# A change to a kernel

A Trainium2 kernel in raw Bass. Each change is traced through the code before it is run; then its result is given, and at the end why.

## The inputs

From the reference program:

~~~python
kernel_name = 'mk_prb_d2_jaxref_r8_84cf0d'
~~~

The reference program's inputs, by name, type and shape:

~~~text
L0_attn_x: float32 [8, 256, 128]
L0_attn_Wq: float32 [128, 128]
L0_attn_Wk: float32 [128, 128]
L0_attn_Wv: float32 [128, 128]
L0_attn_Wo: float32 [128, 128]
L0_attn_bo: float32 [128]
L0_attn_planes_T: float32 [8, 32]
L0_attn_protos_T: float32 [4, 16]
L0_attn_logit_temp: float32 []
L0_ffn_router_w: float32 [128, 8]
L0_ffn_router_b: float32 [8]
L0_ffn_w1: float32 [8, 128, 1024]
L0_ffn_b1: float32 [8, 1024]
L0_ffn_w2: float32 [8, 512, 128]
L0_ffn_b2: float32 [8, 128]
L1_attn_W_q: float32 [128, 128]
L1_attn_W_k: float32 [128, 128]
L1_attn_W_v: float32 [128, 128]
L1_attn_W_b: float32 [128, 4]
L1_attn_conv_w_q: float32 [128, 4]
L1_attn_conv_w_k: float32 [128, 4]
L1_attn_conv_w_v: float32 [128, 4]
L1_attn_fir_short_w: float32 [4, 32, 3]
L1_attn_fir_long_w: float32 [4, 32, 31]
L1_attn_W_fuse1: float32 [512, 256]
L1_attn_b_fuse1: float32 [256]
L1_attn_W_fuse2: float32 [256, 16]
L1_attn_b_fuse2: float32 [16]
L1_attn_others_log_tau: float32 [4]
L1_attn_norm_w: float32 [32]
L1_attn_W_o: float32 [128, 128]
L1_ffn_router_kernel_DE: float32 [128, 8]
L1_ffn_kernel_gating_EDF: float32 [8, 128, 256]
L1_ffn_kernel_up_EDF: float32 [8, 128, 256]
L1_ffn_kernel_down_EFD: float32 [8, 256, 128]
~~~

## The kernel

This version passes the check below. Parts that the changes do not touch are left out, as marked.

~~~python
import numpy as np
import concourse.bass as bass
from concourse import mybir
from contextlib import ExitStack
F32 = mybir.dt.float32
BF16 = mybir.dt.bfloat16
I32 = mybir.dt.int32
ALU = mybir.AluOpType
ACT = mybir.ActivationFunctionType
AX = mybir.AxisListType.X
NT = 16
NB = 8
T = 2048
EPS = 1e-5
NTL = (23, 39)
NPO = 14
ISQ8 = 1.0 / float(np.sqrt(np.float32(8.0)))
class Waits:
# ... lines 19 to 21 left out
    def wait_ge(self, event, more=None):
        sem, value = event if more is None else (event, more)
        if value > self.past.get(id(sem), 0):
            self.past[id(sem)] = value
            self.e.wait_ge(sem, value)
    def wait_all(self, events):
        for event in events:
            self.wait_ge(event)
class Count:
    def __init__(self, sem):
        self.sem = sem
        self.n = 0
    def after(self, instruction):
        instruction.then_inc(self.sem, 1)
        self.n += 1
        return (self.sem, self.n)
# ... lines 38 to 40 left out
class Fills:
# ... lines 42 to 45 left out
        self.of, self.before = {}, {}
# ... lines 47 to 50 left out
        self.before[step] = {self.holder[b]: 0 for b in banks if self.holder[b] is not None}
        for b in banks:
            self.holder[b] = step
    def bank(self, step):
        return self.of[step][0]
    def free(self, step):
        return [self.empty(s) for s in self.before[step]]
    def full(self, step):
        k, n = self.of[step]
        return (self.filled[k], n)
    def empty(self, step):
        k, n = self.of[step]
        return (self.drained[k], n)
# ... lines 64 to 83 left out
def order_one():
# ... lines 85 to 131 left out
    return attn[:lo] + merged([attn[lo:hi], ffn]) + [("weights1",)] + [("back0", n) for n in range(NT)] + last
class Pool:
    def __init__(self, units):
        self.units = {u: -1 for u in units}
    def take(self, at, until, n):
        order = sorted(self.units, key=lambda u: (max(self.units[u], -1), u))[:n]
        assert all(self.units[u] < at for u in order), (at, self.units)
        for u in order:
            self.units[u] = until
# ... lines 141 to 152 stand in the diff
    belows = [("bi", 0), ("bi", 1), ("bo", 0), ("bi", 2), ("bo", 1), ("bi", 3), ("bo", 2), ("bo", 3)]
    rec = [(k, n, u) for n in range(8) for k in ("r0", "r1", "r2") for u in range(2)]
    A += grams + [("din",)] + subs + [("dout",)] + belows + rec
    gs = [[("ga", m), ("hid", m, 0), ("hid", m, 1), ("lg", m), ("pr", m), ("cb", m), ("nm", m)] for m in range(4)]
    fin = [[("fin", u, c) for c in range(2)] for u in range(2)]
    for m, at in enumerate((16, 31, 36)):
        a = A.index(rec[at]) + 1
        A[a:a + 11] = merged([A[a:a + 11], gs[m] + (fin[0] if m == 1 else [])])
    last = gs[3] + fin[1]
# ... lines 162 to 168 stand in the diff
    lo, hi = A.index(("kb",)) + 1, A.index(rec[27])
    weights = {"gr": 0.5, "sub": 1.0, "bi": 0.5, "bo": 0.5, "r0": 0.5, "r1": 0.5, "r2": 0.5}
    backs = [("back1", i) for i in range(2 * NT)]
    return A[:lo] + weighted(A[lo:hi], lambda s: weights.get(s[0], 0), ffn) + merged([A[hi:] + last, backs])
def plan_banks(psum, one, two):
# ... lines 174 to 177 left out
    at = {s: i for i, s in enumerate(one)}
    wide, single = Pool([(0, 1), (2, 3), (4, 5)]), Pool([(6,), (7,)])
    def small(step, s):
# ... lines 181 to 186 left out
        elif s[0] in ("lmm", "sc", "pair"):
# ... lines 188 to 193 left out
        elif s[0] in ("kv", "q", "bucket", "turn", "mt", "av", "half", "h0"):
# ... lines 195 to 203 left out
        elif s[0] in ("ln1", "ds"):
# ... lines 205 to 215 left out
        elif s[0] in ("pj", "gr", "hid", "lg", "fin", "h1"):
            psum.plan(s, ring % 3)
            ring += 1
        elif s[0] in ("bi", "bo", "r1") or (s[0] == "r0" and s[1]):
# ... lines 220 to 230 left out
        elif s[0] in ("t1", "y1"):
            psum.plan(s, psum.bank(("g1", s[1])))
def build(nc, io, out):
    ctx = ExitStack()
    with ctx:
        def sem(name):
            return ctx.enter_context(nc.semaphore(name))
        def sb(name, shape, dt=F32):
            return ctx.enter_context(nc.sbuf_tensor(name, shape, dt))
        ONE, TWO = order_one(), order_two()
        ps = ctx.enter_context(nc.psum_tensor("ps", [128, 4096], F32))
        psum = Fills([sem(f"filled{i}") for i in range(8)], [sem(f"drained{i}") for i in range(8)])
        plan_banks(psum, ONE, TWO)
        def bank(step):
            return ps[:, 512 * psum.bank(step):512 * psum.bank(step) + 512]
        def unit(step):
            return ps[:, 512 * psum.bank(step):512 * psum.bank(step) + 1024]
        def s_full(step):
            return psum.filled[psum.bank(step)]
# ... lines 250 to 256 stand in the diff
        wdesc, jio, rm, thr, low = cst[:, 80:88], cst[:, 88:128], cst[:, 128:256], cst[:, 260:276], cst[:, 276:277]
        onesb = sb("onesb", [128, 128], BF16)
# ... lines 259 to 265 stand in the diff
        cursor, scur = [0], [0]
        def take(n):
            a = cursor[0]
            cursor[0] += n
            assert cursor[0] <= BIGN, cursor
            return BIG[:, a:a + n]
# ... lines 272 to 284 stand in the diff
        wf2 = take(256).rearrange("p (k n) -> p k n", k=2)
        wo1 = take(128)
# ... lines 287 to 297 left out
        wqT, wkv, wkN, woT = take(128), take(256), take(128), take(128)
        BPl, PB, PBd = take(512), take(512), take(128)
        WqP = take(256).rearrange("p (u n) -> p u n", u=2)
# ... lines 301 to 319 left out
        XN0 = EX[:, 2048:4096].rearrange("p (n d) -> p n d", n=NT)
        cursor[0] = shared
        WGUf, WDNf = take(8 * 512), take(8 * 2 * 128)
        WGU = WGUf.rearrange("p (e n) -> p e n", e=8)
# ... lines 324 to 329 stand in the diff
        KNh = take(2048)
        LT = take(2048)
# ... lines 332 to 334 left out
        FS, FL, DEL = take(2048), take(2048), take(2048)
        cursor[0] = early
# ... lines 337 to 344 stand in the diff
        HID = take(4096).rearrange("p (m t) -> p m t", m=2)
        LGt = take(2048)
# ... lines 347 to 350 left out
        st6 = tiny(96).rearrange("p (n k) -> p n k", n=NT)
        mv = tiny(32).rearrange("p (n k) -> p n k", n=NT)
        rs, isc, mhalf = tiny(16), tiny(2), tiny(4)
        lg, oh, oh2, oh1, ex8 = (tiny(128).rearrange("p (n e) -> p n e", n=NT) for _ in range(5))
        l2 = oh
# ... lines 356 to 363 left out
        S = KV1[:, 0:256].rearrange("p (b k) -> p b k", b=8)
# ... lines 365 to 370 left out
        def fv(a):
            return a.rearrange("p (b t) -> p b t", b=8)
        def b4(a):
            return a.rearrange("p (b k) -> p b k", b=4)
        def bc_last(ap, n):
            return ap.rearrange("p (n o) -> p n o", o=1).to_broadcast([128, ap.shape[1], n])
        def bc_mid(ap, n):
# ... lines 378 to 383 stand in the diff
            return c4(a)[:, :, 2 * m:2 * m + 2, :]
        en = lambda a: a.rearrange("p (e n) -> p n e", e=8)
        e3 = lambda a: a.rearrange("p (e n) -> p e n", e=8)
        Dm = DEL.rearrange("p (g i j) -> p g i j", g=2, i=32)
        TTv, DDv, Mv = v3(TT), v3(DEL), v3(TMP)
        LGv = v3(LGt).rearrange("p (b n) k -> p b n k", b=8)
        XSd, YSd = [io["xs0"], io["xs1"]], [io["ys0"], io["ys1"]]
# ... lines 391 to 394 left out
        def blocks(i, w):
            v = DEL[:, 32 * i:32 * i + 1]
# ... lines 397 to 403 stand in the diff
        SCAT_ALL = [16 * 16, 16 * 32]
        d_xs = [sem(f"d_xs{k}") for k in range(4)]
        d_ys = [sem(f"d_ys{k}") for k in range(3)]
        d_ga = [sem(f"d_ga{k}") for k in range(4)]
        d_back = [sem(f"d_back{b}") for b in range(NB)]
        d_out = sem("d_out")
        def ys_stored(n):
            return [(d_ys[k], 16 * ((n - k + 2) // 3)) for k in range(3)]
        pool_made, pb_ready = sem("pool_made"), sem("pb_ready")
        ZERO, ONES, B120, UT, BV1, WQP0, WQP, MPAD0 = 1, 3, 4, 5, 7, 8, 9, 10
        moments_ready, rstd_ready, xn_ready = sem("moments_ready"), sem("rstd_ready"), sem("xn_ready")
        isc_ready = sem("isc_ready")
        oh_ready, pos_ready, ex_ready = sem("oh_ready"), sem("pos_ready"), sem("ex_ready")
        bias_ready = sem("bias_ready")
        exp_done, rz_ready, p_ready = sem("exp_done"), sem("rz_ready"), sem("p_ready")
        bz_ready, m_ready, sel_ready = sem("bz_ready"), sem("m_ready"), sem("sel_ready")
# ... lines 420 to 426 stand in the diff
        beta_tanh, beta_ready, vb_ready, kb_ready, kq_ready = (sem(n) for n in ("beta_tanh", "beta_ready", "vb_ready", "kb_ready", "kq_ready"))
        dd_ready, m_zero, r0_ready = sem("dd_ready"), sem("m_zero"), sem("r0_ready")
        gather_ready, gate_v, gate_tanh, gate_exp, gate_ready = (sem(n) for n in ("gather_ready", "gate_v", "gate_tanh", "gate_exp", "gate_ready"))
        skip_done, sum_ready, square_ready, var_ready, rms_ready, ot_ready = (sem(n) for n in ("skip_done", "sum_ready", "square_ready", "var_ready", "rms_ready", "ot_ready"))
        steps_v, tanh1_ready = sem("steps_v"), sem("tanh1_ready")
        block = ctx.enter_context(nc.Block())
        @block.sync
        def _(e):
            w = Waits(e)
            xf = io["x"].rearrange("(n p) d -> p n d", p=128)
# ... lines 437 to 445 left out
            w.wait_ge(d_w0, W0_ALL)
            e.dma_start(W1.rearrange("p (e n) -> p e n", e=8), io["w1"].rearrange("e p n -> p e n")).then_inc(d_w1, 16)
            e.dma_start(b12f, io["b12"]).then_inc(d_w1, 16)
# ... lines 449 to 455 stand in the diff
            e.dma_start(bf2h, io["bf2"]).then_inc(d_w3, 16)
            e.dma_start(lth, io["lt"]).then_inc(d_w3, 16)
            e.dma_start(rk1, io["rk1"]).then_inc(d_w3, 16)
            e.dma_start(wf1, io["wf1"].rearrange("(k p) n -> p k n", p=128)).then_inc(d_w3, 16)
            e.dma_start(bf1, io["bf1"]).then_inc(d_w3, 16)
            e.dma_start(wf2, io["wf2"].rearrange("(k p) n -> p k n", p=128)).then_inc(d_w3, 16)
            e.dma_start(wo1, io["wo1"]).then_inc(d_w3, 16)
# ... lines 463 to 473 left out
            for s in ONE:
                if s[0] == "x0":
                    fetch(0, s[1])
                elif s[0] == "y0":
# ... lines 478 to 483 stand in the diff
            for s in TWO:
# ... lines 485 to 495 left out
        def _(e):
            w = Waits(e)
            reg = {}
            def layernorm(name, c, base):
                step = (name, c)
                for j in range(4):
                    w.wait_ge(xn_ready, base + 4 * c + j + 1)
                    if j == 0:
                        w.wait_ge(d_c, C_ALL)
                        w.wait_all(psum.free(step))
                    src = (XN1 if base else XN0)[:, 4 * c + j, :]
                    t = e.transpose(bank(step)[:, 128 * j:128 * j + 128], src, ident[:, :])
                t.then_inc(s_full(step), 1)
            def router(L, weights, name, chunks):
                step = ("rt", L)
                for c in chunks:
                    if c == 0:
# ... lines 513 to 519 stand in the diff
                step = ("ds", L)
                w.wait_ge(pool_made, UT)
                w.wait_all(psum.free(step))
                w.wait_ge(oh_ready, L + 1)
# ... lines 524 to 529 stand in the diff
                    router(0, rw, "ln0", (c - 1,))
            router(0, rw, "ln0", (3,))
            step = ("wp",)
            w.wait_all(psum.free(step))
            e.matmul(bank(step)[:, :], wkN, BPl, start=True, stop=True).then_inc(s_full(step), 1)
            def sorted_in(step, J):
                w.wait_ge(d_xs[J % 4], 16 * (J // 4 + 1))
                w.wait_all(psum.free(step))
                e.transpose(bank(step)[:, 0:128], XS[J % 4], ident[:, :]).then_inc(s_full(step), 1)
            for s in ONE:
                k = s[0]
                if k == "proj":
                    b = s[1]
                    w.wait_ge(psum.empty(("wp",)))
                    for gg in range(2):
                        step = s + (gg,)
                        w.wait_all(psum.free(step))
# ... lines 547 to 566 stand in the diff
                    for v in range(2):
                        w.wait_all(psum.free(s + (v,)))
                    for g in range(4):
                        w.wait_ge(psum.empty(("proj", b, g // 2)))
                        for q in range(4):
# ... lines 572 to 574 left out
                            if g == 3 and q % 2:
                                t.then_inc(s_full(step), 1)
                elif k == "bucket":
# ... lines 578 to 580 left out
                    w.wait_all(psum.free(s))
# ... lines 582 to 587 left out
                    t.then_inc(s_full(s), 1)
                elif k == "turn":
                    w.wait_ge(psum.empty(("bucket", s[1])))
                    w.wait_all(psum.free(s))
                    for f in range(4):
                        t = e.transpose(bank(s)[:, 128 * f:128 * f + 128], EVb[:, 128 * f:128 * f + 128], ident[:, :])
                    t.then_inc(s_full(s), 1)
# ... lines 595 to 674 left out
                elif k == "t0":
                    j = s[1]
                    w.wait_ge(psum.empty(("f0a", j)))
                    w.wait_all(psum.free(s))
                    for i in range(4):
                        t = e.transpose(bank(s)[:, 128 * i:128 * i + 128], SS[j % 2][:, 128 * i:128 * i + 128], ident[:, :])
                    t.then_inc(s_full(s), 1)
                elif k == "y0":
                    j = s[1]
                    w.wait_ge(psum.empty(("t0", j)))
                    w.wait_all(psum.free(s))
# ... lines 686 to 688 left out
                    e.matmul(bank(s)[:, 0:128], ohT[:, j:j + 1].to_broadcast([128, 128]), b12[:, 1024:1152],
                             start=False, stop=True).then_inc(s_full(s), 1)
# ... lines 691 to 694 left out
                elif k == "rt":
                    w.wait_ge(d_w3, W3_ALL)
                    router(1, rk1, "ln1", (s[2],))
            def products(step, u, parts, n):
                for b in range(4):
                    for h in range(4):
                        r = slice(32 * h, 32 * h + 32)
                        for k, (lhs, rhs) in enumerate(parts):
                            t = e.matmul(bank(step)[r, 32 * b:32 * b + 32], c4(lhs)[r, 4 * u + b, n, :], rhs[r, 4 * u + b, :],
                                         start=(k == 0), stop=(k == len(parts) - 1))
                t.then_inc(s_full(step), 1)
            for s in TWO:
                k = s[0]
                if k == "ds":
# ... lines 709 to 721 stand in the diff
                    w.wait_all(psum.free(s))
                    for c in range(8):
# ... lines 724 to 727 left out
                    t.then_inc(s_full(s), 1)
                elif k == "bi":
                    g = s[1]
                    w.wait_ge(dd_ready, 1)
                    w.wait_all(psum.free(s))
# ... lines 733 to 737 left out
                    t.then_inc(s_full(s), 1)
                elif k == "bo":
                    g = s[1]
                    w.wait_ge(psum.empty(("bi", g)))
                    w.wait_all(psum.free(s))
# ... lines 743 to 746 left out
                    t.then_inc(s_full(s), 1)
                elif k == "r0":
                    _, n, u = s
                    if n:
                        w.wait_ge(psum.empty(("rs", n - 1, u)))
                        w.wait_all(psum.free(s))
                        products(s, u, [(kbT, S)], n)
                elif k == "r1":
# ... lines 755 to 760 left out
                    w.wait_all(psum.free(s))
                    products(s, u, [(TT, Rr)], n)
                elif k == "r2":
                    _, n, u = s
                    w.wait_ge(psum.empty(("r1", n, u)))
                    if n < 7:
                        step = ("rs", n, u)
                        w.wait_all(psum.free(step))
                        products(step, u, [(KNh, Ur)], n)
                    step = ("ro", n, u)
                    w.wait_all(psum.free(step))
                    products(step, u, ([(qnT, S)] if n else []) + [(LT, Ur)], n)
                elif k == "hid":
                    _, m, j = s
                    w.wait_ge(fs_ready, 1)
# ... lines 776 to 783 stand in the diff
                    w.wait_all(psum.free(s))
                    for j in range(2):
                        w.wait_ge(psum.empty(("hid", m, j)))
                        t = e.matmul(bank(s)[:, :], wf2[:, j, :], part(HID[:, j, :], m), start=(j == 0), stop=(j == 1))
                    t.then_inc(s_full(s), 1)
                elif k == "fin":
                    _, u, c = s
                    w.wait_ge(ot_ready, 2 * u + 2)
                    w.wait_ge(scaled_ready, 1)
                    w.wait_all(psum.free(s))
# ... lines 794 to 796 left out
                    t.then_inc(s_full(s), 1)
                elif k == "h1":
                    sorted_in(s, NTL[0] + s[1])
                elif k == "g1":
                    j = s[1]
                    w.wait_ge(ex_ready, 2)
                    w.wait_ge(d_w2, W2_ALL)
                    w.wait_ge(psum.empty(("h1", j)))
                    w.wait_all(psum.free(s))
                    reg[j] = e.value_load(exi[0:1, j:j + 1], min_val=0, max_val=7)
                    e.matmul(bank(s)[:, :], XsT[(NTL[0] + j) % 2], WGUf[:, bass.ds(reg[j] * 512, 512)], start=True, stop=True).then_inc(s_full(s), 1)
                elif k == "t1":
                    j = s[1]
                    w.wait_all(psum.free(s))
                    for i in range(2):
                        t = e.transpose(bank(s)[:, 128 * i:128 * i + 128], SS[(NTL[0] + j) % 2][:, 128 * i:128 * i + 128], ident[:, :])
                    t.then_inc(s_full(s), 1)
# ... lines 814 to 821 left out
        def _(e):
# ... lines 823 to 825 left out
            def settle():
                w.wait_ge(own.last)
            def to_heads(dst, src):
                return e.transpose(dst, src)
# ... lines 830 to 938 left out
            for s in ONE:
# ... lines 940 to 1048 left out
                elif k == "g0":
# ... lines 1050 to 1054 left out
                    e.scalar_tensor_tensor(SS[j % 2], TH2[j % 2], 1.0, bank(step)[:, :], ALU.add, ALU.mult).then_inc(s_empty(step), 1)
# ... lines 1056 to 1064 left out
                    normalise(XN1, c)
                seen.add(s)
# ... lines 1067 to 1073 stand in the diff
            e.tensor_copy(lg, bank(step)[:, 0:128].rearrange("p (n e) -> p n e", n=NT)).then_inc(s_empty(step), 1)
            w.wait_ge(psum.empty(step))
            first_max(lg, mx8, oh1)
            own.after(e.scalar_tensor_tensor(l2, oh1, -1e30, lg, ALU.mult, ALU.add))
            settle()
            first_max(l2, m2, oh2)
            count(1, [oh1, oh2])
            fl_last = [(fir0_ready, 2), (fir0_ready, 2)]
            hv = [slice(0, 4), slice(4, 8)]
            for s in TWO:
                k = s[0]
                if k == "ds":
# ... lines 1086 to 1097 left out
                    own.after(e.tensor_scalar(z2[:, 48:64], z2[:, 32:48], 1.0, None, ALU.add))
                    settle()
# ... lines 1100 to 1129 stand in the diff
                    w.wait_ge(ssq_ready, 3 * x + 2)
                    e.tensor_scalar(ssq, ssq, 1e-6, None, ALU.add).then_inc(ssq_ready, 1)
                    w.wait_ge(rnorm_ready, x + 1)
                    own.after(e.reciprocal(rn, rn))
                    settle()
# ... lines 1135 to 1141 stand in the diff
                    for j in range(1, 3):
                        t = e.scalar_tensor_tensor(fv(FS), VP[:, :, 28 + j:284 + j], fs_w[:, j:j + 1], fv(FS), ALU.mult, ALU.add)
# ... lines 1144 to 1148 left out
                elif k == "fd":
                    _, j, u = s
                    o = fv(FL)[:, 4 * u:4 * u + 4, :]
                    w.wait_ge(fl_last[u])
                    fl_last[u] = own.after(e.scalar_tensor_tensor(o, VP[:, 4 * u:4 * u + 4, j:j + 256], fl_w[:, j:j + 1], o, ALU.mult, ALU.add))
                elif k == "fj":
                    w.wait_ge(acc_done, 2 * (NPO - 1))
                    w.wait_ge(fl_last[0])
                    w.wait_ge(fl_last[1])
                    e.tensor_tensor(FL, FL, ACC, ALU.add).then_inc(fl_ready, 1)
                elif k == "beta":
                    for c in range(4):
                        step = ("beta", c)
                        w.wait_ge(psum.full(step))
                        to_heads(TMP[:, 512 * c:512 * c + 512], bank(step)[:, :]).then_inc(s_empty(step), 1)
# ... lines 1164 to 1166 left out
                elif k == "kb":
                    w.wait_ge(norm_ready, 1)
                    to_heads(knT, KNh).then_inc(kq_ready, 1)
                    w.wait_ge(kb_ready, 1)
                    to_heads(kbT, KBh).then_inc(kq_ready, 1)
# ... lines 1172 to 1280 left out
                elif k == "cb":
                    m = s[1]
                    lv = gate_views(m)[0]
                    fs, fl, dl, vh = part4(FSh, m), part4(FLh, m), part4(DEL, m), part4(Vh, m)
# ... lines 1285 to 1329 left out
                elif k == "g1":
# ... lines 1331 to 1338 left out
                    e.tensor_tensor(ss[:, 0:256], th[:, 256:512], bank(s)[:, 256:512], ALU.mult).then_inc(s_empty(s), 1)
# ... lines 1340 to 1346 left out
        def _(e):
            w = Waits(e)
            e.dma_start(ident[:, :], io["ident"]).then_inc(d_c, 16)
            e.dma_start(cst[:, 0:408], io["cst"]).then_inc(d_c, 16)
            e.dma_start(misc[:, 0:32], io["misc"]).then_inc(d_wa, 16)
            e.dma_start(rw, io["rw"]).then_inc(d_wa, 16)
            e.dma_start(wkN, io["wkN"]).then_inc(d_wa, 16)
            e.dma_start(BPl, io["BPl"]).then_inc(d_wa, 16)
            e.dma_start(PB, io["PB"]).then_inc(d_wa, 16)
            e.dma_start(wqT, io["wqT"]).then_inc(d_w0, 16)
            e.dma_start(wkv, io["wkv"]).then_inc(d_w0, 16)
            e.dma_start(woT, io["woT"]).then_inc(d_w0, 16)
            e.dma_start(bo_b, io["bo"]).then_inc(d_w0, 16)
            for c in range(4):
                sl = slice(4 * c, 4 * c + 4)
                w.wait_ge(moments_ready, c + 1)
# ... lines 1363 to 1369 stand in the diff
                    j = J - 2
                    w.wait_ge(psum.full(("f0g", j) if j < NTL[0] else ("g1", j - NTL[0])))
                e.activation(XsT[J % 2], bank(s)[:, 0:128], ACT.Copy).then_inc(s_empty(s), 1)
            for c in range(4):
                transposed(("ln0", c), c)
            w.wait_ge(d_wa, WA_ALL)
# ... lines 1376 to 1378 left out
            e.activation(Wproj.rearrange("p (g q n) -> p q g n", g=4, q=4), bank(step).rearrange("p (q g n) -> p q g n", q=4, g=4), ACT.Copy).then_inc(s_empty(step), 1)
            for s in ONE:
                k = s[0]
                if k == "proj":
                    b = s[1]
                    for gg in range(2):
# ... lines 1385 to 1388 left out
                        e.activation(TH[:, 2 * gg:2 * gg + 2, :], bank(step)[:, :].rearrange("p (g t) -> p g t", g=2), ACT.Tanh).then_inc(s_empty(step), 1)
                elif k == "kv":
                    w.wait_ge(psum.full(s))
                    e.activation(KV[:, 2 * s[1]:2 * s[1] + 2, :], bank(s).rearrange("p (n c) -> p n c", n=2), ACT.Copy).then_inc(s_empty(s), 1)
# ... lines 1393 to 1428 left out
                elif k == "norm":
# ... lines 1430 to 1432 left out
                    e.activation(ATT, bank(s)[:, 0:256], ACT.Copy).then_inc(s_empty(s), 1)
                elif k == "h0":
                    sorted_in(s, s[1])
                elif k == "g0":
# ... lines 1437 to 1441 left out
                    e.activation(TH2[j % 2], bank(step)[:, :], ACT.Tanh, scale=0.5).then_inc(s_empty(step), 1)
                elif k == "t0":
# ... lines 1444 to 1447 left out
                    e.activation(ST[j % 2], bank(s)[:, :], ACT.Copy, scale=0.5).then_inc(s_empty(s), 1)
                elif k == "ln1":
                    transposed(s, s[1])
            w.wait_ge(d_w3, W3_ALL)
            e.activation(itau, lth, ACT.Exp).then_inc(itau_exp, 1)
            hv = [slice(0, 4), slice(4, 8)]
            npt = 0
            for s in TWO:
                k = s[0]
                if k == "ds":
# ... lines 1458 to 1461 left out
                    w.wait_ge(mixing_v, 3)
# ... lines 1463 to 1492 stand in the diff
                    for u in range(2):
                        h = slice(1024 * u, 1024 * u + 1024)
                        w.wait_ge(heads_ready, 2 * x + u + 1)
                        e.activation(TMP[:, h], dst[:, h], ACT.Square).then_inc(sq_ready, 1)
# ... lines 1497 to 1503 stand in the diff
                    _, j, u = s
                    half = slice(4 * u, 4 * u + 4)
                    src = VP[:, half, j:j + 256]
                    if j == 31 - NPO:
                        w.wait_ge(heads_ready, 4)
                        e.activation(fv(ACC)[:, half, :], src, ACT.Copy, scale=fl_w[:, j:j + 1]).then_inc(pt_ready, 1)
                    else:
                        w.wait_ge(acc_done, npt - 3)
                        e.activation(PT[npt % 4].rearrange("p (b t) -> p b t", b=4), src, ACT.Copy, scale=fl_w[:, j:j + 1]).then_inc(pt_ready, 1)
                        npt += 1
                elif k == "beta":
# ... lines 1515 to 1517 left out
                    e.activation(be, v3(TMP)[:, :, 0], ACT.Tanh, scale=0.5).then_inc(beta_tanh, 1)
                elif k == "bi":
# ... lines 1520 to 1522 left out
                    e.activation(Mv[:, 16 * g:16 * g + 16, 0:16], bank(s)[:, 0:256].rearrange("p (c k) -> p c k", k=16),
                                 ACT.Copy, scale=low).then_inc(s_empty(s), 1)
                elif k == "r2":
# ... lines 1526 to 1529 left out
                    e.activation(c4(DEL)[:, 4 * u:4 * u + 4, n, :], b4(bank(step)[:, 0:128]), ACT.Copy).then_inc(s_empty(step), 1)
                elif k == "hid":
                    _, m, j = s
                    w.wait_ge(psum.full(s))
                    e.activation(part(HID[:, j, :], m), fv(bank(s)[:, :]), ACT.Gelu, bias=bf1[:, j:j + 1]).then_inc(s_empty(s), 1)
                elif k == "pr":
# ... lines 1536 to 1538 left out
                    e.activation(q[0], lv[:, :, :, 3], ACT.Tanh, scale=0.5).then_inc(gate_tanh, 1)
# ... lines 1540 to 1550 left out
                elif k == "g1":
# ... lines 1552 to 1556 left out
                    e.activation(TH2[J % 2][:, 0:256], bank(s)[:, 0:256], ACT.Tanh, scale=0.5).then_inc(tanh1_ready, 1)
                elif k == "t1":
# ... lines 1559 to 1562 left out
                        w.wait_ge(psum.full(("y1", j - 2)))
                    e.activation(ST[J % 2][:, 0:256], bank(s)[:, 0:256], ACT.Copy, scale=0.5).then_inc(s_empty(s), 1)
# ... lines 1565 to 1570 stand in the diff
            e.memset(b12z, 0.0).then_inc(pool_made, 1)
            w.wait_ge(d_c, C_ALL)
# ... lines 1573 to 1575 left out
            e.memset(WqP, 0.0).then_inc(pool_made, 1)
            w.wait_ge(d_w0, W0_ALL)
            w.wait_ge(pool_made, WQP0)
            e.tensor_copy(WqP.rearrange("p u (h c) -> p (u h) c", c=16)[:, :, 0:8], wqT.rearrange("p (h d) -> p h d", d=8)).then_inc(pool_made, 1)
# ... lines 1580 to 1584 left out
            def gather(L, idx, k, n):
# ... lines 1586 to 1588 left out
                e.indirect_dma_start(GA[idx % 4], None, YSd[L],
                                     bass.IndirectOffsetOnAxis(ap=posi[:, 16 * k + n:16 * k + n + 1], axis=0)).then_inc(d_ga[idx % 4], 16)
            seen = set()
            for s in ONE:
# ... lines 1593 to 1604 left out
                elif k == "ln1":
                    sl = slice(4 * s[1], 4 * s[1] + 4)
# ... lines 1607 to 1612 stand in the diff
                        w.wait_ge(event)
                    if ("norm", n // 2) in seen:
                        w.wait_ge(psum.empty(("wo", n // 2)))
                    e.indirect_dma_start(X[:, n, :], None, YSd[0], bass.IndirectOffsetOnAxis(ap=posi[:, n:n + 1], axis=0),
# ... lines 1617 to 1624 stand in the diff
                k = s[0]
                if k == "scatter1":
                    w.wait_ge(pos_ready, 2)
                    w.wait_ge(d_zero[1], ZERO_ALL[1])
                    scatter(1, s[1] // NT, s[1] % NT, XN1)
                elif k == "fp" and s[1] > 31 - NPO:
# ... lines 1631 to 1633 left out
                    a = fv(ACC)[:, 4 * u:4 * u + 4, :]
                    e.tensor_tensor(a, a, PT[na % 4].rearrange("p (b t) -> p b t", b=4), ALU.add).then_inc(acc_done, 1)
                    na += 1
                elif k == "beta":
                    w.wait_ge(beta_ready, 1)
                    w.wait_ge(d_scat[1], SCAT_ALL[1])
                    e.tensor_tensor(v3(VBh), v3(Vh), bc_last(be, 32), ALU.mult).then_inc(vb_ready, 1)
# ... lines 1641 to 1643 left out
                elif k == "dout":
                    w.wait_ge(beta_tanh, 1)
                    e.memset(TMP, 0.0).then_inc(m_zero, 1)
                elif k == "cb":
# ... lines 1648 to 1650 left out
                    vh = part4(Vh, m)
                    e.tensor_tensor(vh, vh, last4(gate_views(m)[2][3], 32), ALU.mult).then_inc(skip_done, 1)
# ... lines 1653 to 1655 left out
def kernel(**inputs):
# ... lines 1657 to 1676 left out
    a["PB"] = pb.reshape(128, 512)
    a["bo"] = _np.broadcast_to(g["L0_attn_bo"], (128, 128))
    misc = _np.zeros((128, 32), f)
# ... lines 1680 to 1684 left out
    a["b12"] = _np.tile(_np.concatenate([g["L0_ffn_b1"], g["L0_ffn_b2"]], axis=1), (3, 1))
    a["wqkv1"] = _np.stack([g["L1_attn_W_q"], g["L1_attn_W_k"], g["L1_attn_W_v"]])
# ... lines 1687 to 1693 stand in the diff
    a["wf1"], a["bf1"] = g["L1_attn_W_fuse1"], g["L1_attn_b_fuse1"].reshape(2, 128).T
    wf2 = _np.zeros((256, 4, 32), f)
    wf2[:, :, 0:4] = g["L1_attn_W_fuse2"].reshape(256, 4, 4)
    a["wf2"] = wf2.reshape(256, 128)
    a["bf2"] = _np.repeat(g["L1_attn_b_fuse2"].reshape(4, 4), 32, axis=0)
    a["lt"] = _np.repeat(g["L1_attn_others_log_tau"], 32).reshape(128, 1)
# ... lines 1700 to 1702 left out
    a["ident"] = _np.eye(128, dtype=f)
    p = _np.arange(128)
# ... lines 1705 to 1721 left out
    arrays, io = {}, {}
    for name, v in a.items():
        v = _np.ascontiguousarray(v)
        arrays[f"in_{name}"] = v
        io[name] = nc.dram_tensor(f"in_{name}", v.shape, _mybir.dt.from_np(v.dtype), kind="ExternalInput").ap()
    for name, n in (("xs0", 23), ("ys0", 23), ("xs1", 39), ("ys1", 39)):
        io[name] = nc.dram_tensor(name, (128 * n, 128), _mybir.dt.float32, kind="Internal").ap()
# ... lines 1729 to 1732 left out
~~~

## The check

Each version is built for the chip and then run in the instruction-level simulator with its race detector on. The run must end, and the outputs must be finite and agree with the reference within bounds. A version can fail by a data race, a semaphore race, a deadlock, NaN or inf, wrong values, a read of memory that it has not written, or a refusal by the build. The simulator fills memory that was never written with NaN and refuses most reads of bytes that still belong to an earlier tile. The race detector takes semaphore waits and drains, with what follows from them, as order. Queue order serves between TensorE's matmuls and transposes, except in the row-tile case below; on another engine it does not order a compute instruction's write after an earlier compute instruction's read, whatever the distance. It also counts as data races, when nothing orders them, two engines on one PSUM bank and 32-partition quadrant, reads included; two matmuls from different row tiles of one tiling mode into one bank and quadrant; and two Pool instructions in which different Q7 cores both read or both write the same 16 partitions, the cores being counted from each operand's start partition. A wait on an engine's compute instruction covers its earlier compute instructions. Most reads of SBUF or PSUM bytes last written under another tensor's name are refused, padding included.

## Change 1, to the kernel above

~~~diff
--- before.py
+++ after.py
@@ -141,12 +141,12 @@
         return order
 def order_two():
     A = []
-    for w in (2, 1, 0):
+    for w in (1, 0, 2):
         A += [("pj", w, c) for c in range(4)]
         if w == 1:
-            A += [("ds", 1)] + [("scatter1", n) for n in range(2 * NT)] + [("taps", 2), ("taps", 1), ("l2", 1)]
+            A += [("ds", 1)] + [("scatter1", n) for n in range(2 * NT)] + [("l2", 1)]
         elif w == 0:
-            A += [("taps", 0), ("l2", 0)]
+            A += [("l2", 0)]
     A += [("vh",), ("firs",), ("beta",), ("kb",), ("qq",)]
     grams = [("gr", g) for g in range(8)]
     subs = [("sub", i) for i in range(2, 16)]
@@ -162,7 +162,7 @@
     def spread(lo, hi, steps):
         a, b = A.index(lo) + 1, A.index(hi)
         A[a:b] = merged([A[a:b], steps])
-    spread(("l2", 0), rec[6], [("fp", k, u) for k in range(31 - NPO, 31) for u in range(2)])
+    spread(("vh",), rec[6], [("fp", k, u) for k in range(31 - NPO, 31) for u in range(2)])
     spread(grams[0], rec[12], [("fd", k, u) for k in range(1, 31 - NPO) for u in range(2)])
     A.insert(A.index(rec[12]), ("fj",))
     ffn = pipelined((("y1", 4), ("g1", 2), ("t1", 3), ("h1", 1), ("x1", 0)), NTL[1])
@@ -250,7 +250,7 @@
         def s_empty(step):
             return psum.drained[psum.bank(step)]
         X = sb("X", [128, NT, 128])
-        XT = sb("XT", [128, T])
+        XT = sb("XT", [128, NB, 259])
         ident = sb("ident", [128, 128])
         cst = sb("cst", [128, 512])
         mask8, maskGL = cst[:, 0:16], cst[:, 16:80]
@@ -259,7 +259,7 @@
         UTb = sb("UTb", [128, 128], BF16)
         OHb = sb("OHb", [128, 128], BF16)
         ohT = sb("ohT", [128, 40], BF16)
-        small = sb("small", [128, 1900])
+        small = sb("small", [128, 1876])
         KV1 = sb("KV1", [128, 768])
         BIGN = 45526
         BIG = sb("BIG", [128, BIGN])
@@ -272,13 +272,12 @@
         def tiny(n):
             a = scur[0]
             scur[0] += n
-            assert scur[0] <= 1900
+            assert scur[0] <= 1876
             return small[:, a:a + n]
         misc = take(64)
         rb_b, lt_b = misc[:, 0:8], misc[:, 8:9]
         wqkv1 = take(384).rearrange("p (w n) -> p w n", w=3)
         wb1 = take(128)
-        cw = take(12).rearrange("p (w k) -> p w k", w=3)
         fs_w, fl_w, nw, bf2h, rk1, lth = take(3), take(31), take(1), take(4), take(8), take(1)
         wf1 = take(4 * 256).rearrange("p (k n) -> p k n", k=4)
         bf1 = take(2)
@@ -324,6 +323,7 @@
         WDN = WDNf.rearrange("p (e j n) -> p e j n", e=8, j=2)
         VP = take(8 * 286).rearrange("p (b t) -> p b t", b=8)
         Vh = take(2048)
+        WC = Vh[:, 0:1536].rearrange("p (w k n) -> p w k n", w=3, k=4)
         VBh = take(2048)
         XN1 = VBh.rearrange("p (n d) -> p n d", n=NT)
         KQT = take(4096)
@@ -337,8 +337,8 @@
         ACC = take(2048)
         PT = [take(1024) for _ in range(4)]
         cursor[0] = early
-        PRE = [take(8 * 259).rearrange("p (b t) -> p b t", b=8) for _ in range(2)]
-        Y = take(2048)
+        Ykq = {1: take(2048), 0: take(2048)}
+        take(2096)
         TMP = take(2048)
         cursor[0] = early
         DELf = take(2048)
@@ -378,6 +378,9 @@
             return ap.rearrange("p (o e) -> p o e", o=1).to_broadcast([128, n, ap.shape[1]])
         def last4(ap, n):
             return ap.rearrange("p b (n o) -> p b n o", o=1).to_broadcast([128, 8, 2, n])
+        def tokens(n):
+            o = 3 + 128 * (n % 2)
+            return XT[:, n // 2, o:o + 128]
         def part(a, m):
             return fv(a)[:, :, 64 * m:64 * m + 64]
         def part4(a, m):
@@ -397,7 +400,8 @@
             return bass.AP(v.tensor, v.offset, [list(v.ap[0]), [528, 2], [1024, 2], [1, w]])
         d_x = [sem(f"d_x{c}") for c in range(4)]
         d_c, d_wa, d_w0, d_w1, d_w3, d_w2 = (sem("d_" + n) for n in ("c", "wa", "w0", "w1", "w3", "w2"))
-        C_ALL, WA_ALL, W0_ALL, W1_ALL, W3_ALL, W2_ALL = 32, 80, 64, 48, 208, 48
+        C_ALL, WA_ALL, W0_ALL, W1_ALL, W3_ALL, W2_ALL, WC_ALL = 32, 80, 64, 48, 192, 48, 16
+        d_wc = sem("d_wc")
         d_zero = [sem(f"d_zero{i}") for i in range(2)]
         ZERO_ALL = [16 * 6, 16 * 10]
         d_scat = [sem(f"d_scatter{i}") for i in range(2)]
@@ -420,7 +424,7 @@
         back_done = sem("back_done")
         itau_exp, scaled_ready = sem("itau_exp"), sem("scaled_ready")
         pad_ready, mixing_v, mixing_a = sem("pad_ready"), sem("mixing_v"), sem("mixing_a")
-        tap0_ready, taps_ready, tanh_ready, conv_ready = (sem(n) for n in ("tap0_ready", "taps_ready", "tanh_ready", "conv_ready"))
+        xt_pad, wc_ready = sem("xt_pad"), sem("wc_ready")
         heads_ready, sq_ready, ssq_ready, rnorm_ready, norm_ready = (sem(n) for n in ("heads_ready", "sq_ready", "ssq_ready", "rnorm_ready", "norm_ready"))
         fir0_ready, fs_ready, fl_ready = sem("fir0_ready"), sem("fs_ready"), sem("fl_ready")
         pt_ready, acc_done = sem("pt_ready"), sem("acc_done")
@@ -449,7 +453,6 @@
             e.dma_start(W2r.rearrange("p (e j n) -> p e j n", e=8, j=4), io["w2"].rearrange("e (j p) n -> p e j n", p=128)).then_inc(d_w1, 16)
             e.dma_start(wqkv1, io["wqkv1"].rearrange("w p n -> p w n")).then_inc(d_w3, 16)
             e.dma_start(wb1, io["wb1"]).then_inc(d_w3, 16)
-            e.dma_start(cw, io["cw"].rearrange("p (w k) -> p w k", w=3)).then_inc(d_w3, 16)
             e.dma_start(fs_w, io["fsw"]).then_inc(d_w3, 16)
             e.dma_start(fl_w, io["flw"]).then_inc(d_w3, 16)
             e.dma_start(nw, io["nw"]).then_inc(d_w3, 16)
@@ -478,6 +481,7 @@
                     store(0, s[1])
                 elif s[0] == "weights1":
                     w.wait_ge(psum.full(("y0", NTL[0] - 1)))
+                    e.dma_start(WC, io["cwr"].rearrange("p (w k n) -> p w k n", w=3, k=4)).then_inc(d_wc, 16)
                     e.dma_start(WGU[:, :, 0:256], io["wg"].rearrange("e p n -> p e n")).then_inc(d_w2, 16)
                     e.dma_start(WGU[:, :, 256:512], io["wu"].rearrange("e p n -> p e n")).then_inc(d_w2, 16)
                     e.dma_start(WDN, io["wd"].rearrange("e (j p) n -> p e j n", p=128)).then_inc(d_w2, 16)
@@ -513,7 +517,7 @@
                         w.wait_all(psum.free(step))
                     w.wait_ge(psum.empty((name, c)))
                     for i in range(4 * c, 4 * c + 4):
-                        t = e.matmul(bank(step)[:, 8 * i:8 * i + 8], XT[:, 128 * i:128 * i + 128], weights, start=True, stop=True)
+                        t = e.matmul(bank(step)[:, 8 * i:8 * i + 8], tokens(i), weights, start=True, stop=True)
                 if c == 3:
                     t.then_inc(s_full(step), 1)
             def dispatch(L):
@@ -524,6 +528,7 @@
                 e.matmul(bank(step)[:, 0:128], UTb[:, :], OHb[:, :], start=True, stop=True)
                 e.matmul(bank(step)[:, 128:256], onesb[:, :], OHb[:, :], start=True, stop=True).then_inc(s_full(step), 1)
             w.wait_ge(d_wa, WA_ALL)
+            w.wait_ge(xt_pad, 1)
             for c in range(4):
                 layernorm("ln0", c, 0)
                 if c:
@@ -547,20 +552,20 @@
                         for h in range(2):
                             g = 2 * gg + h
                             t = e.matmul(bank(step)[:, 256 * h:256 * h + 256], Wproj[:, 128 * g:128 * g + 128],
-                                         XT[:, 256 * b:256 * b + 256], start=True, stop=True)
+                                         XT[:, b, 3:259], start=True, stop=True)
                         t.then_inc(s_full(step), 1)
                 elif k == "kv":
                     w.wait_ge(d_w0, W0_ALL)
                     w.wait_all(psum.free(s))
                     for i in range(2):
                         n = 2 * s[1] + i
-                        t = e.matmul(bank(s)[:, 256 * i:256 * i + 256], XT[:, 128 * n:128 * n + 128], wkv, start=True, stop=True)
+                        t = e.matmul(bank(s)[:, 256 * i:256 * i + 256], tokens(n), wkv, start=True, stop=True)
                     t.then_inc(s_full(s), 1)
                 elif k == "q":
                     _, c, u = s
                     w.wait_ge(pool_made, WQP)
                     w.wait_all(psum.free(s))
-                    e.matmul(bank(s), WqP[:, u, :], XT[:, 512 * c:512 * c + 512], start=True, stop=True).then_inc(s_full(s), 1)
+                    e.matmul(bank(s), WqP[:, u, :], XT[:, 2 * c:2 * c + 2, 3:259], start=True, stop=True).then_inc(s_full(s), 1)
                 elif k == "lmm":
                     _, b, i = s
                     w.wait_ge(pb_ready, 1)
@@ -709,13 +714,16 @@
                     dispatch(1)
                 elif k == "pj":
                     _, v, c = s
-                    w.wait_all(psum.free(s))
-                    e.matmul(bank(s)[:, :], wqkv1[:, v, :], XT[:, 512 * c:512 * c + 512], start=True, stop=True).then_inc(s_full(s), 1)
+                    w.wait_ge(wc_ready, 1)
+                    w.wait_all(psum.free(s))
+                    for j in range(4):
+                        t = e.matmul(bank(s)[:, :], WC[:, v, j, :], XT[:, 2 * c:2 * c + 2, j:j + 256], start=(j == 0), stop=(j == 3))
+                    t.then_inc(s_full(s), 1)
                 elif k == "beta":
                     for c in range(4):
                         step = ("beta", c)
                         w.wait_all(psum.free(step))
-                        e.matmul(bank(step)[:, :], wb1, XT[:, 512 * c:512 * c + 512], start=True, stop=True).then_inc(s_full(step), 1)
+                        e.matmul(bank(step)[:, :], wb1, XT[:, 2 * c:2 * c + 2, 3:259], start=True, stop=True).then_inc(s_full(step), 1)
                 elif k == "gr":
                     g = s[1]
                     w.wait_ge(kq_ready, 3)
@@ -776,8 +784,8 @@
                     w.wait_ge(fl_ready, 1)
                     w.wait_ge(gather_ready, m + 1)
                     w.wait_all(psum.free(s))
-                    for r, src in enumerate((XT[:, :], FS, FL, DELf)):
-                        t = e.matmul(bank(s)[:, :], wf1[:, r, 128 * j:128 * j + 128], part(src, m), start=(r == 0), stop=(r == 3))
+                    for r, src in enumerate((XT[:, :, 3 + 64 * m:67 + 64 * m], part(FS, m), part(FL, m), part(DELf, m))):
+                        t = e.matmul(bank(s)[:, :], wf1[:, r, 128 * j:128 * j + 128], src, start=(r == 0), stop=(r == 3))
                     t.then_inc(s_full(s), 1)
                 elif k == "lg":
                     m = s[1]
@@ -1067,7 +1075,6 @@
             w.wait_ge(itau_exp, 1)
             own.after(e.reciprocal(itau, itau))
             w.wait_ge(d_w3, W3_ALL)
-            own.after(e.tensor_scalar(cw, cw, 0.5, None, ALU.mult))
             e.tensor_scalar(wo1, wo1, nw, None, ALU.mult).then_inc(scaled_ready, 1)
             step = ("rt", 1)
             w.wait_ge(psum.full(step))
@@ -1100,30 +1107,14 @@
                     own.after(e.reciprocal(z2[:, 48:64], z2[:, 48:64]))
                     settle()
                     weights_done = own.after(e.tensor_tensor(z2[:, 32:48], z2[:, 32:48], z2[:, 48:64], ALU.mult))
-                elif k == "taps":
-                    x = (2, 1, 0).index(s[1])
-                    pre, yv, tv = PRE[x % 2], fv(Y), fv(TMP)
-                    dst = VP[:, :, 30:286] if s[1] == 2 else yv
-                    w.wait_ge(pad_ready, 3)
-                    for u, h in enumerate(hv):
-                        w.wait_ge(tap0_ready, 2 * x + u + 1)
-                        for j in range(1, 4):
-                            t = e.scalar_tensor_tensor(yv[:, h, :], pre[:, h, j:j + 256], cw[:, s[1], j:j + 1], yv[:, h, :], ALU.mult, ALU.add)
-                            if j < 3:
-                                own.after(t)
-                                settle()
-                        t.then_inc(taps_ready, 1)
-                    for u, h in enumerate(hv):
-                        w.wait_ge(tanh_ready, 2 * x + u + 1)
-                        w.wait_ge(taps_ready, 2 * x + u + 1)
-                        e.scalar_tensor_tensor(dst[:, h, :], tv[:, h, :], 1.0, yv[:, h, :], ALU.add, ALU.mult).then_inc(conv_ready, 1)
                 elif k == "l2":
                     x = 1 - s[1]
                     dst = KNh if s[1] == 1 else Qh
                     for u in range(2):
                         h = slice(1024 * u, 1024 * u + 1024)
-                        w.wait_ge(conv_ready, 3 + 2 * x + u)
-                        to_heads(dst[:, h], Y[:, h]).then_inc(heads_ready, 1)
+                        for c in (2 * u, 2 * u + 1):
+                            w.wait_ge(psum.empty(("pj", s[1], c)))
+                        to_heads(dst[:, h], Ykq[s[1]][:, h]).then_inc(heads_ready, 1)
                     for u in range(2):
                         w.wait_ge(sq_ready, 2 * x + u + 1)
                         e.tensor_reduce(ssq[:, 32 * u:32 * u + 32], v3(TMP)[:, 32 * u:32 * u + 32, :], AX, ALU.add).then_inc(ssq_ready, 1)
@@ -1135,7 +1126,9 @@
                     w.wait_ge(heads_ready, 2 * x + 2)
                     e.tensor_tensor(v3(dst), v3(dst), bc_last(rn, 32), ALU.mult).then_inc(norm_ready, 1)
                 elif k == "vh":
-                    w.wait_ge(conv_ready, 2)
+                    for c in range(4):
+                        w.wait_ge(psum.full(("pj", 0, c)))
+                        w.wait_ge(psum.empty(("pj", 2, c)))
                     own.after(to_heads(fv(Vh), VP[:, :, 30:286]))
                 elif k == "firs":
                     w.wait_ge(fir0_ready, 1)
@@ -1363,7 +1356,7 @@
                 e.activation(rs[:, sl], rs[:, sl], ACT.Sqrt).then_inc(rstd_ready, 1)
             def transposed(step, c):
                 w.wait_ge(psum.full(step))
-                e.activation(XT[:, 512 * c:512 * c + 512], bank(step)[:, :], ACT.Copy).then_inc(s_empty(step), 1)
+                e.activation(XT[:, 2 * c:2 * c + 2, 3:259], bank(step).rearrange("p (b t) -> p b t", b=2), ACT.Copy).then_inc(s_empty(step), 1)
             def sorted_in(s, J):
                 w.wait_ge(psum.full(s))
                 if J >= 2:
@@ -1463,30 +1456,9 @@
                     e.activation(z2[:, 32:48], z2[:, 32:48], ACT.Exp).then_inc(mixing_a, 1)
                 elif k == "pj":
                     _, v, c = s
-                    x = (2, 1, 0).index(v)
-                    w.wait_ge(pad_ready, 2)
-                    w.wait_ge(psum.full(s))
-                    if x == 2:
-                        w.wait_ge(taps_ready, 2)
-                    e.activation(PRE[x % 2][:, 2 * c:2 * c + 2, 3:259], bank(s)[:, :].rearrange("p (b t) -> p b t", b=2),
-                                 ACT.Copy).then_inc(s_empty(s), 1)
-                elif k == "taps":
-                    v = s[1]
-                    x = (2, 1, 0).index(v)
-                    w.wait_ge(scaled_ready, 1)
-                    for c in range(1, 4):
-                        w.wait_ge(psum.empty(("pj", v, c)))
-                    if x == 1:
-                        w.wait_ge(conv_ready, 2)
-                    elif x == 2:
-                        w.wait_ge(heads_ready, 2)
-                    for h in hv:
-                        e.activation(fv(Y)[:, h, :], PRE[x % 2][:, h, 0:256], ACT.Copy, scale=cw[:, v, 0:1]).then_inc(tap0_ready, 1)
-                    if x == 2:
-                        w.wait_ge(ssq_ready, 2)
-                    for u, h in enumerate(hv):
-                        w.wait_ge(taps_ready, 2 * x + u + 1)
-                        e.activation(fv(TMP)[:, h, :], fv(Y)[:, h, :], ACT.Tanh).then_inc(tanh_ready, 1)
+                    w.wait_ge(psum.full(s))
+                    dst = VP[:, 2 * c:2 * c + 2, 30:286] if v == 2 else fv(Ykq[v])[:, 2 * c:2 * c + 2, :]
+                    e.activation(dst, bank(s).rearrange("p (b t) -> p b t", b=2), ACT.Silu).then_inc(s_empty(s), 1)
                 elif k == "l2":
                     x = 1 - s[1]
                     dst = KNh if s[1] == 1 else Qh
@@ -1497,7 +1469,7 @@
                     w.wait_ge(ssq_ready, 3 * x + 3)
                     e.activation(rn, ssq, ACT.Sqrt).then_inc(rnorm_ready, 1)
                 elif k == "firs":
-                    w.wait_ge(conv_ready, 2)
+                    w.wait_ge(pad_ready, 1)
                     e.activation(fv(FS), VP[:, :, 28:284], ACT.Copy, scale=fs_w[:, 0:1]).then_inc(fir0_ready, 1)
                     e.activation(fv(FL), VP[:, :, 0:256], ACT.Copy, scale=fl_w[:, 0:1]).then_inc(fir0_ready, 1)
                 elif k == "fp":
@@ -1565,6 +1537,7 @@
         @block.gpsimd
         def _(e):
             w = Waits(e)
+            e.memset(XT[:, :, 0:3], 0.0).then_inc(xt_pad, 1)
             e.memset(ZR, 0.0).then_inc(pool_made, 1)
             e.memset(mhalf, -0.5).then_inc(pool_made, 1)
             e.memset(onesb[:, :], 1.0).then_inc(pool_made, 1)
@@ -1607,6 +1580,10 @@
                     w.wait_ge(pool_made, 2)
                     w.wait_ge(moments_ready, 4 + s[1] + 1)
                     e.tensor_tensor(rs[:, sl], rs[:, sl], mhalf, ALU.pow).then_inc(rstd_ready, 1)
+                elif k == "weights1":
+                    w.wait_ge(d_wc, WC_ALL)
+                    w.wait_ge(d_w3, W3_ALL)
+                    e.tensor_tensor(WC, WC, wqkv1.rearrange("p w (o n) -> p w o n", o=1).to_broadcast([128, 3, 4, 128]), ALU.mult).then_inc(wc_ready, 1)
                 elif k == "back0":
                     n = s[1]
                     for event in ys_stored(NTL[0]):
@@ -1617,8 +1594,6 @@
                                          compute_op=ALU.add).then_inc(d_back[n // 2], 16)
                 seen.add(s)
             w.wait_ge(psum.empty(("ln1", 3)))
-            for s in PRE:
-                e.memset(s[:, :, 0:3], 0.0).then_inc(pad_ready, 1)
             e.memset(VP[:, :, 0:30], 0.0).then_inc(pad_ready, 1)
             na = 0
             for s in TWO:
@@ -1687,7 +1662,8 @@
     wb = _np.zeros((128, 4, 32), f)
     wb[:, :, 0] = g["L1_attn_W_b"]
     a["wb1"] = wb.reshape(128, 128)
-    a["cw"] = _np.concatenate([g["L1_attn_conv_w_q"], g["L1_attn_conv_w_k"], g["L1_attn_conv_w_v"]], axis=1)
+    cw = _np.stack([g["L1_attn_conv_w_q"], g["L1_attn_conv_w_k"], g["L1_attn_conv_w_v"]])
+    a["cwr"] = _np.broadcast_to(cw.transpose(0, 2, 1).reshape(1, 1536), (128, 1536))
     a["fsw"] = g["L1_attn_fir_short_w"].reshape(128, 3)
     a["flw"] = g["L1_attn_fir_long_w"].reshape(128, 31)
     a["nw"] = _np.tile(g["L1_attn_norm_w"], 4).reshape(128, 1)
~~~

### Trace

1. Hunks in order.
 - `order_two`: weights run (1, 0, 2); the `taps` steps go; `fp` spreads from `("vh",)`.
 - `XT` becomes [128, 8, 259]; `small` drops from 1900 to 1876; `cw` goes.
 - `WC` is placed in `Vh[:, 0:1536]`; `Ykq` replaces `PRE` and `Y`; `tokens(n)` is added.
 - `W3_ALL` 208 to 192, with new `d_wc`, `xt_pad`, `wc_ready`; `tap0_ready`, `taps_ready`, `tanh_ready`, `conv_ready` go.
 - Sync: the `cw` load goes, a `WC` load comes at `weights1`.
 - TensorE: `XT` operands are reindexed; `pj` becomes four accumulating matmuls over shifted windows; `hid` reads the new view.
 - VectorE: the halving of `cw` and the `taps` branch go; `l2` and `vh` get new waits.
 - ScalarE: `transposed` writes 3:259; `pj` applies Silu straight into `VP` or `Ykq`; `taps` goes; `firs` waits `pad_ready` 1.
 - Pool: memset of the `XT` pads, product into `WC`, no `PRE` memsets. Host: `cwr`.

2. Space. `XT` grows by 8*259 - 2048 = 24 floats and `small` shrinks by 24, so the sum is unchanged. In BIG, `PRE` plus `Y` took 2*2072 + 2048 = 6192; now 2048 + 2048 + 2096 = 6192, so `TMP` keeps its place relative to `early`. `take(12)` leaves. Whether `tiny` fits 1876 rests on left-out lines.

3. Semaphore totals. The removed `cw` DMA was one of 13 on `d_w3`: 208 - 16 = 192. `d_wc` gets one DMA, 16 = `WC_ALL`. `pad_ready` now gets one increment, and its remaining waiter asks 1. All consistent.

4. Values. `cw.transpose(0, 2, 1)` gives [3, 4, 128], flattened as (w, k, n), and `WC` is viewed "p (w k n)". So WC[p,w,k,n] = wqkv1[p,w,n]*cw[w][n][k]. For j=0 the moving window is `XT[:, b, 0:256]`, with three zeros first; for j=3 it is 3:259, the tokens themselves. That is the old tap order. Old result: y/2*(1+tanh(y/2)), which equals y*sigmoid(y), i.e. Silu. Accumulation has start at j=0 and stop at j=3 in one bank of 512 columns. Equal.

5. Does anything read the pads of `XT` unwritten? Pool does `e.memset(XT[:, :, 0:3], 0.0).then_inc(xt_pad, 1)` and TensorE waits `xt_pad` 1 before any `XT` read. ScalarE writes only columns 3:259. `tokens(15)` gives block 7, offset 131, ending at 259. Closed.

6. `WC`: the DMA raises `d_wc`; Pool waits it and `W3_ALL`, multiplies and raises `wc_ready`; `pj` waits `wc_ready`. The later overwrite of `Vh` by `vh` waits `psum.empty(("pj", 2, c))` for all four c, hence follows the last TensorE reads of `WC`. What layer 0 keeps in those bytes before the load is in left-out lines.

7. Does `Ykq` collide with `ACC` and `PT`? All start at `early`: `Ykq[1]` shares bytes with `ACC`, `Ykq[0]` with `PT[0]` and `PT[1]`. The first `fp` (j = 17) waits `heads_ready` 4, which comes after both `to_heads` copies of `Ykq[1]` (1, 2) and of `Ykq[0]` (3, 4). Later `PT` writes follow that ScalarE wait. Closed.

8. `TMP`: the removed `taps` branch carried `ssq_ready` 2. In `l2` with x=1, ScalarE's Square into `TMP` waits `heads_ready` 3, a VectorE instruction later than the x=0 reductions, and a wait covers that engine's earlier ones. Closed.

9. New writer of `VP`. Before, VectorE wrote `VP[:, :, 30:286]` in `taps` and ScalarE's `firs` waited `conv_ready` 2. Now ScalarE writes it itself: `e.activation(dst, bank(s)..., ACT.Silu).then_inc(s_empty(s), 1)` with `dst = VP[:, 2 * c:2 * c + 2, 30:286]` for v == 2. Readers on the same engine are `firs`, `VP[:, :, 28:284]` and `VP[:, :, 0:256]`, and `fp`, `VP[:, half, j:j + 256]`.

10. What orders them? Walk ScalarE's queue: `("pj", 2, 0)` to `("pj", 2, 3)`, then `("vh",)`, for which the printed branch chain has nothing between `l2` and `firs`, then `firs` or the first `fp`, as `merged` places them. `firs` waits only `pad_ready` 1, Pool's memset, whose own wait is `psum.empty(("ln1", 3))`, long before `pj`. The first `fp` waits `heads_ready` 4, raised in `l2` of weight 0, which needs the empties of `pj` 0, not of `pj` 2. Neither names `psum.empty(("pj", 2, c))`. VectorE's `vh` waits on those, but it hands ScalarE nothing before these reads.

11. Could queue order serve instead? `("pj", 2, 3)` writes blocks 6 and 7 at columns 30:286, and `firs` reads blocks 0 to 7 at 28:284 right behind it: 254 shared columns per block. The detector takes waits and drains as order, with queue order named only for TensorE. The Trainium skill's VectorE page says a same-engine read-after-write can return stale data with no semaphore between, and names a ScalarE accumulator output read as the next op's `scale`. The removed code held exactly such waits: ScalarE's `taps` waited `psum.empty(("pj", v, c))` for c in 1 to 3 before reading `PRE`, which ScalarE had written. Those waits left with the block. So the read of `VP` has no order against its write.

12. VectorE side: `l2` waits `psum.empty(("pj", s[1], c))` for c = 2u, 2u+1 before reading `Ykq`, and `vh` waits the four empties of `pj` 2. Later VectorE `VP` reads follow those. The omission is on ScalarE alone.

13. Weighing: values, counts and aliases agree; `xt_pad` and `wc_ready` close their new accesses. The unordered ScalarE write-then-read of `VP` is present on every schedule, because no wait on the completion of `pj` 2's last write, c = 3, precedes the first `firs` or `fp`. The detector should report it as a data race. Left-out lines (the earlier tenants of `WC`'s bytes, the `tiny` total) are the smaller unknowns.

Verdict before the run: it fails with a data race (chance of passing: 8 in 100).

### Result

The version failed with a data race.

~~~text
RaceCondition: Single-core race (core 0)
READ(BIG) without proper synchronization with prior op WRITE(BIG) which is Activation instruction #250, but this READ is only synchronized with Activation instructions through #249.
Prior Instruction I-9555 : ACT Activation wait:S[filled0]>=57 out=[dt.float32@BIG_set+13516:[[45526, 128], [286, 2], [1, 256]]] in=[dt.float32@ps_set:[[4096, 128], [1, 512]], 0, 1, 0] func=ActivationFunctionType.Silu  update:S[drained0]++1
Current Instruction I-9561 : ACT Activation wait:S[pad_ready]>=1 out=[dt.float32@BIG_set+37778:[[45526, 128], [1, 2048]]] in=[dt.float32@BIG_set+12942:[[45526, 128], [286, 8], [1, 256]], 0, dt.float32@BIG_set+576:[[45526, 128], [1, 1]], 0] func=ActivationFunctionType.Copy  update:S[fir0_ready]++1
~~~

## Trying a fix

Steps 10 and 11 found it. Activation #250 writes at 13516 = 12914 + 572 + 30, so it is `("pj", 2, 1)`; I-9561 is `firs`, reading `VP` from column 28, ordered only through #249. `fp` has the same gap, and no `pad_ready` wait of its own; a ScalarE `vh` branch serves both.

~~~diff
--- before.py
+++ after.py
@@ -1469,4 +1469,8 @@
                     w.wait_ge(ssq_ready, 3 * x + 3)
                     e.activation(rn, ssq, ACT.Sqrt).then_inc(rnorm_ready, 1)
+                elif k == "vh":
+                    w.wait_ge(pad_ready, 1)
+                    for c in range(4):
+                        w.wait_ge(psum.empty(("pj", 2, c)))
                 elif k == "firs":
                     w.wait_ge(pad_ready, 1)
~~~

`("vh",)` follows the last `pj` and precedes `firs` and every `fp`, so all ScalarE reads of `VP` come after its four writes and Pool's memset. The awaited increments belong to earlier instructions, so no deadlock arises, and each bank's next drain follows through `psum.free`. No count or space changes. The remaining risk is a later fault hidden by this one, in the reused bytes or left-out lines. Chance of passing: 85 in 100.

The patched version passed the check.

The run confirms that waiting on the `pj` 2 drains cures the race; the patched version was not run on a chip. No run tested the waits for `fp` alone. An `fp` that comes behind a `firs` holding these waits would need none of its own; which of the two comes first rests on the unprinted `merged`.

## Why change 1 failed

The rule comes from the check: waits and drains, with what follows from them, give order, and between two compute instructions of one engine queue order by itself serves only TensorE's matmuls and transposes, the row-tile case apart. Before the change VectorE wrote `VP`, and `firs` waited on that write through `conv_ready` 2.

On a chip the outcome is unclear. The Trainium skill measures stale same-engine reads on VectorE, and on ScalarE only an accumulator output used as `scale`; this ScalarE pair was not run.

The trace in hindsight. Steps 9 to 11 decided it. One sentence of step 11 is too wide: "the read of `VP` has no order against its write". The message counts Activation as ordered through #249, likely c = 0: c = 3 shares its bank, TensorE fills that bank again only after c = 0's drain, and ScalarE waits for that fill. The pair the message names is c = 1, where step 11 worked c = 3. The other numbers recount: 6192 floats on both sides, 192 for `W3_ALL`, 254 shared columns. Steps 2 and 6 left the `tiny` total and the earlier tenants of `WC` open, and step 10 rested on the unprinted `merged`. The patched version passes the check with these unchanged, which settles the first two for the simulator; the place of `fp` against `firs` no longer matters, since the waits stand before both.

To carry over. When a change moves a buffer's writer onto the engine that also reads it, check that the reader is still ordered after the new writer's completion, by a wait or a drain or what follows from one; on an engine other than TensorE the check does not take queue order for it. The deleted cross-engine wait may have been its only order.
